# A change to a kernel

A Trainium2 kernel in raw Bass. Each change is traced through the code before it is run; then its result is given, and at the end why.

## The inputs

From the reference program:

~~~python
kernel_name = 'mk_dlrm_tower_d1_rec_r8_f699b3'
~~~

The reference program's inputs, by name, type and shape:

~~~text
dense_ctx: float32 [2048, 16]
ids: int32 [2048, 27]
tbl_0: float32 [125000, 128]
tbl_1: float32 [12500, 128]
tbl_2: float32 [12500, 128]
tbl_3: float32 [1000, 128]
tbl_4: float32 [12500, 128]
tbl_5: float32 [1000, 128]
tbl_6: float32 [12500, 128]
tbl_7: float32 [1000, 128]
tbl_8: float32 [1000, 128]
tbl_9: float32 [12500, 128]
tbl_10: float32 [1250, 128]
tbl_11: float32 [1000, 128]
tbl_12: float32 [12500, 128]
tbl_13: float32 [1000, 128]
tbl_14: float32 [1000, 128]
tbl_15: float32 [1000, 128]
tbl_16: float32 [1250, 128]
tbl_17: float32 [12500, 128]
tbl_18: float32 [1250, 128]
tbl_19: float32 [12500, 128]
tbl_20: float32 [12500, 128]
tbl_21: float32 [1250, 128]
tbl_22: float32 [1000, 128]
tbl_23: float32 [1000, 128]
tbl_24: float32 [1000, 128]
tbl_25: float32 [1000, 128]
tbl_26: float32 [1000, 128]
W_top1: float32 [367, 512]
b_top1: float32 [512]
W_top2: float32 [512, 256]
b_top2: float32 [256]
W_top3: float32 [256, 1]
~~~

## The kernel

This version passes the check below.

~~~python
from contextlib import ExitStack
import numpy as np
import concourse.bass as bass
from concourse import mybir
F32 = mybir.dt.float32
F32R = mybir.dt.float32r
I32 = mybir.dt.int32
ALU = mybir.AluOpType
ACT = mybir.ActivationFunctionType
P = 128
BATCH = 2048
NF = 27
DIM = 128
DENSE = 16
HID1, HID2 = 512, 256
M1, M2 = HID1 // P, HID2 // P
TILES = 2
PAIR = TILES * P
PAIRS = BATCH // PAIR
LAST = PAIRS - 1
VOCAB_ONEHOT = 1000
ROWS = 125
ROWS_PER = VOCAB_ONEHOT // ROWS
ONEHOT = [3, 5, 7, 8, 11, 13, 14, 15, 22, 23, 26]
GATHERED = [f for f in range(NF) if f not in ONEHOT]
NG, NO = len(GATHERED), len(ONEHOT)
SLOT_FEATURE = GATHERED + ONEHOT
ONEHOT_RING = 3
SETS = [list(range(NO // 2)), list(range(NO // 2, NO))]
HELD = max(len(features) for features in SETS)
LOOKUPS = [(0, 0, 2), (1, 0, 1), (1, 1, 2), (0, 2, 2), (1, 3, 2), (0, 4, 2), (1, 5, 2), (0, 6, 2), (1, 7, 1)]
IDS_SLOTS = 5
EMB_BANKS = 3
TURNS_A_BANK = 4
TURN_BANKS = -(-NG // TURNS_A_BANK)
def list_lookups():
    out, pieces = [], 0
    for group, p0, pairs in LOOKUPS:
        for k in SETS[group]:
            out.append((p0, k, p0, pairs, pieces))
            pieces += pairs
    return out
LOOKUP_LIST = list_lookups()
def cycle_lookups(p):
    return [i for i, lookup in enumerate(LOOKUP_LIST) if lookup[0] == p]
def turns_ahead(p, at):
    banks = [(t, n) for t in range(TILES if p == 0 else 1) for n in range(TURN_BANKS)]
    n = at - (len(cycle_lookups(p)) - len(banks))
    return banks[n:n + 1] if n >= 0 else []
def list_banks():
    out = []
    for p in range(PAIRS):
        for at, i in enumerate(cycle_lookups(p)):
            out += [("turn", p * TILES + t, n) for t, n in turns_ahead(p, at)]
            out.append(("look", i))
        if p > 0:
            out += [("turn", p * TILES + 1, n) for n in range(TURN_BANKS)]
    return out
BANK_LIST = list_banks()
BANK_INDEX = {bank: i for i, bank in enumerate(BANK_LIST)}
HALVES, ABREAST = 2, 2
QUARTERS = HALVES * ABREAST
GROUPS = P // QUARTERS
GRAM_COLS = ABREAST * NF
HALF_ROWS = P // HALVES
GRAM_PART = HALF_ROWS + GRAM_COLS
GROUPS_A_BANK = 8
GRAM_BANKS = 2
TILE_GRAMS = GROUPS // GROUPS_A_BANK
PAIR_GRAMS = TILES * TILE_GRAMS
RUN = TILES * GROUPS
SHIFTS = 14
FIRSTS = NF - 1
STEP_FIRSTS = (9, 9, 8)
STEPS = len(STEP_FIRSTS)
DENSE_PART = 0
DENSE_AT = 32
STORE_ROWS = 32
PAD = STORE_ROWS - NF
DRAM_ROWS = NF + 2 * PAD
MLP_CHUNKS = M1 + TILES
LAST_CHUNKS = M1 + 1
STAGES = 4
NQ = P
QUAD = 1
DENSE_COLUMN = (STEPS - 1) * P + DENSE_PART
def product_place(first, shift):
    step = min(first // STEP_FIRSTS[0], STEPS - 1)
    place = (shift - 1) * STEP_FIRSTS[step] + first - step * STEP_FIRSTS[0]
    if step == STEPS - 1:
        place += DENSE
    return step, place
def folded_pairs():
    seen, out = set(), []
    for first in range(FIRSTS):
        for shift in range(1, SHIFTS + 1):
            row, other = divmod(first * NF + first + shift, NF)
            pair = frozenset((row, other))
            if pair in seen:
                continue
            seen.add(pair)
            step, place = product_place(first, shift)
            slot = row if place >= row else row - NF
            out.append((step * P + place - slot, slot, other))
    assert len(out) == NF * (NF - 1) // 2
    return out
def build(nc, dense_t, ids_rows, ids_onehot, gathered_tables, onehot_tables, w1, w2, w3, b1, b2, out):
    with ExitStack() as ctx:
        def sb(name, shape, dt=F32):
            return ctx.enter_context(nc.sbuf_tensor(name, shape, dt))
        def sem(name):
            return ctx.enter_context(nc.semaphore(name))
        def bank(name):
            return ctx.enter_context(nc.psum_tensor(name, [P, 512], F32))
        idx = sb("idx", [P, PAIRS, TILES * NG], I32)
        ids_b = sb("ids_b", [P, IDS_SLOTS, TILES * PAIR], I32)
        rows = sb("rows", [P, TILES, NG, DIM])
        emb = sb("emb", [P, TILES, P, NF])
        gram = sb("gram", [P, ABREAST, NF, RUN])
        z = sb("z", [P, STEPS, PAIR])
        table_hi = sb("table_hi", [P, NO, ROWS_PER, DIM], F32R)
        table_lo = sb("table_lo", [P, NO, ROWS_PER, DIM], F32R)
        onehot = sb("onehot", [P, ONEHOT_RING, ROWS_PER * PAIR], F32R)
        ident = sb("ident", [P, P])
        w1_sb = sb("w1_sb", [P, STEPS, HID1])
        w2_sb = sb("w2_sb", [P, M1, HID2])
        columns = sb("columns", [P, M2 + M1 + M2])
        w3_sb = columns[:, 0:M2]
        b1_sb = columns[:, M2:M2 + M1]
        b2_sb = columns[:, M2 + M1:]
        rows23 = sb("rows23", [P, 2, HID2])
        b2_row, w3_row = rows23[:, 0, :], rows23[:, 1, :]
        dense = sb("dense", [P, 2, PAIR])
        held = sb("held", [P, HELD, PAIR])
        h1 = sb("h1", [P, M1, PAIR])
        y = sb("y", [P, 2, TILES])
        last_row = dense[0:1, 0, 0:P]
        row_id_i = z[:, STEPS - 1, 0:ROWS_PER].bitcast(I32)
        products = nc.dram_tensor("products", (2, DRAM_ROWS, NF, QUARTERS, RUN), F32)
        last_products = nc.dram_tensor("last_products", (TILES, DRAM_ROWS, NF, QUARTERS, GROUPS), F32)
        part = ROWS_PER * DIM
        gram_flat = gram[:, :, :, :].rearrange("p s j g -> p (s j g)")
        stages = [gram_flat[0:ROWS, k * part:(k + 1) * part] for k in range(STAGES - 1)]
        stages.append(h1[0:ROWS, :, :].rearrange("p m b -> p (m b)"))
        first_ids_i = rows23[0:NO, :, :].rearrange("k p b -> k (p b)").bitcast(I32)
        first_ids = table_lo[0:NO, NO - 1, 0:2 * PAIR // DIM, :].rearrange("k j d -> k (j d)")
        picks = sb("picks", [NO, NO], F32R)
        emb_ps = [bank(f"emb_ps{i}") for i in range(EMB_BANKS)]
        gram_ps = [bank(f"gram_ps{i}") for i in range(GRAM_BANKS)]
        mlp_ps = [bank(f"mlp_ps{i}") for i in range(2)]
        row_id = bank("row_id")
        spread_ps = mlp_ps
        rows_ps = spread_ps[(NO - 2) % len(spread_ps)]
        row_ps = row_id[0:1, P:2 * P]
        last1_ps = [emb_ps[0], emb_ps[1], emb_ps[2], gram_ps[0]]
        last2_ps = [gram_ps[1], mlp_ps[0]]
        HALF_TABLE = part // GRAM_BANKS
        idx_loaded = [sem(f"idx_loaded{i}") for i in range(2)]
        ids_first = sem("ids_first")
        ids_first_f = sem("ids_first_f")
        picks_placed = sem("picks_placed")
        ids_spread = sem("ids_spread")
        ids_loaded = [sem(f"ids_loaded{i}") for i in range(IDS_SLOTS)]
        table_loaded = [sem(f"table_loaded{i}") for i in range(NO)]
        weights_loaded = sem("weights_loaded")
        dense_loaded = [sem(f"dense_loaded{i}") for i in range(2)]
        dense_placed = sem("dense_placed")
        held_taken = sem("held_taken")
        held_placed = sem("held_placed")
        gathered = [[sem(f"gathered{t}_{i}") for i in range(TURN_BANKS)] for t in range(TILES)]
        ident_steps = sem("ident_steps")
        table_rounded = sem("table_rounded")
        table_shown = sem("table_shown")
        table_split = sem("table_split")
        numbered = sem("numbered")
        onehot_ready = sem("onehot_ready")
        onehot_read = sem("onehot_read")
        turned = sem("turned")
        emb_taken = sem("emb_taken")
        gram_full = sem("gram_full")
        gram_taken = sem("gram_taken")
        products_out = sem("products_out")
        z_loaded = sem("z_loaded")
        last_z_loaded = [[sem(f"last_z_loaded{t}_{s}") for s in range(STEPS)] for t in range(TILES)]
        last_products_out = [sem(f"last_products_out{t}") for t in range(TILES)]
        mlp_full = sem("mlp_full")
        mlp_taken = sem("mlp_taken")
        columns_loaded = sem("columns_loaded")
        rows_spread = sem("rows_spread")
        rows_placed = sem("rows_placed")
        biased = sem("biased")
        scored = sem("scored")
        row_turned = sem("row_turned")
        row_taken = sem("row_taken")
        y_stored = [sem(f"y_stored{i}") for i in range(2)]
        Z_LOADS = STEPS
        TABLE_PARTS = ((0, 120), (120, ROWS))
        def step_places(step):
            first = DENSE if step == STEPS - 1 else 0
            return first, first + STEP_FIRSTS[step] * SHIFTS
        def stored_rows(q):
            half, s = divmod(q, ABREAST)
            row = half * HALF_ROWS + s * NF
            pad = PAD if q == QUARTERS - 1 else 0
            return row - pad, row - pad + STORE_ROWS, PAD - pad
        def turn_bank(n):
            return n * TURNS_A_BANK, min(TURNS_A_BANK, NG - n * TURNS_A_BANK)
        def turns_before(p, t, n=0):
            return (p * TILES + t) * TURN_BANKS + n
        def pieces_by(i):
            return LOOKUP_LIST[i][4] + LOOKUP_LIST[i][3]
        def tile_end(p, t):
            last = BANK_INDEX[("turn", p * TILES + t, TURN_BANKS - 1)]
            looks = [BANK_INDEX[("look", i)] for i, lookup in enumerate(LOOKUP_LIST) if lookup[0] == p]
            return max([last] + looks) + 1
        def store_position(engine, t, q):
            row, end, to = stored_rows(q)
            engine.dma_start(last_products[t, to:to + STORE_ROWS, :, q, :],
                             gram[row:end, q % ABREAST, :, t * GROUPS:(t + 1) * GROUPS]
                             ).then_inc(last_products_out[t], 16)
        block = ctx.enter_context(nc.Block())
        @block.sync
        def _(sp):
            def load_ids(i):
                _, k, p0, pairs, _ = LOOKUP_LIST[i]
                if i - NO >= IDS_SLOTS:
                    sp.wait_ge(onehot_ready, pieces_by(i - IDS_SLOTS))
                slot = (i - NO) % IDS_SLOTS
                width = pairs * PAIR
                sp.dma_start(ids_b[:, slot, 0:width], ids_onehot[k:k + 1, p0 * PAIR:p0 * PAIR + width]
                             .rearrange("k b -> (k b)").partition_broadcast(P)).then_inc(ids_loaded[slot], 16)
            def lookups_of(p):
                return [i for i, lookup in enumerate(LOOKUP_LIST) if lookup[0] == p]
            def load_dense(p):
                if p >= 2:
                    sp.wait_ge(dense_placed, p - 1)
                sp.dma_start(dense[DENSE_AT:DENSE_AT + DENSE, p % 2, :], dense_t[:, p * PAIR:(p + 1) * PAIR]
                             ).then_inc(dense_loaded[p % 2], 16)
            def load_table(n):
                if n >= STAGES:
                    sp.wait_ge(table_split, (n - STAGES + 1) * GRAM_BANKS)
                table = onehot_tables[n].rearrange("(p j) d -> p (j d)", j=ROWS_PER)
                for p0, p1 in TABLE_PARTS:
                    sp.dma_start(stages[n % STAGES][p0:p1, :], table[p0:p1, :]).then_inc(table_loaded[n], 16)
            def store_products(p):
                sp.wait_ge(gram_taken, (p + 1) * PAIR_GRAMS)
                for q in range(QUARTERS):
                    row, end, to = stored_rows(q)
                    sp.dma_start(products[p % 2, to:to + STORE_ROWS, :, q, :], gram[row:end, q % ABREAST, :, :]
                                 ).then_inc(products_out, 16)
            def entries(p, step):
                first = step * STEP_FIRSTS[0]
                offset = ((p % 2 * DRAM_ROWS + PAD) * NF + first * (NF + 1) + 1) * PAIR
                return bass.AP(products, offset, [[PAIR, SHIFTS], [(NF + 1) * PAIR, STEP_FIRSTS[step]], [1, PAIR]])
            def store_tile(t):
                sp.wait_ge(gram_taken, LAST * PAIR_GRAMS + (t + 1) * TILE_GRAMS)
                for q in range(QUARTERS if t == 0 else QUARTERS // 2):
                    store_position(sp, t, q)
            def tile_entries(t, step):
                first = step * STEP_FIRSTS[0]
                offset = ((t * DRAM_ROWS + PAD) * NF + first * (NF + 1) + 1) * P
                return bass.AP(last_products, offset, [[P, SHIFTS], [(NF + 1) * P, STEP_FIRSTS[step]], [1, P]])
            def load_tile_z(t):
                sp.wait_ge(mlp_full, (LAST - 1) * MLP_CHUNKS + M1)
                sp.wait_ge(last_products_out[t], QUARTERS * 16)
                c0 = t * P
                for step in range(STEPS):
                    first, end = step_places(step)
                    sp.dma_start(z[first:end, step, c0:c0 + P], tile_entries(t, step)
                                 ).then_inc(last_z_loaded[t][step], 16)
            def load_z(p):
                if p > 0:
                    sp.wait_ge(mlp_full, (p - 1) * MLP_CHUNKS + M1)
                sp.wait_ge(products_out, (p + 1) * QUARTERS * 16)
                for step in range(STEPS):
                    first, end = step_places(step)
                    sp.dma_start(z[first:end, step, :], entries(p, step)).then_inc(z_loaded, 16)
            def store_y(p):
                sp.wait_ge(scored, (p + 1) * TILES)
                sp.dma_start(out[p * PAIR:(p + 1) * PAIR, :].rearrange("(s t) o -> s (t o)", t=TILES), y[:, p % 2, :]
                             ).then_inc(y_stored[p % 2], 16)
            def store_tile_y(t):
                first = LAST * PAIR + t * P
                if t == TILES - 1:
                    sp.wait_ge(row_taken, 1)
                    sp.dma_start(out[first:first + P, :].rearrange("n o -> o n"), last_row
                                 ).then_inc(y_stored[LAST % 2], 16)
                else:
                    sp.wait_ge(scored, LAST * TILES + t + 1)
                    sp.dma_start(out[first:first + P, :], y[:, LAST % 2, t:t + 1]).then_inc(y_stored[LAST % 2], 16)
            sp.dma_start(idx[:, 0, :], ids_rows[0, :, :]).then_inc(idx_loaded[0], 16)
            sp.dma_start(first_ids_i, ids_onehot[:, 0:2 * PAIR]).then_inc(ids_first, 16)
            for n in range(NO):
                load_table(n)
                if n == STAGES:
                    sp.dma_start(idx[:, 1:PAIRS, :], ids_rows[1:PAIRS, :, :].rearrange("a p f -> p a f")
                                 ).then_inc(idx_loaded[1], 16)
                if n == STAGES - 1:
                    for dst, src in ((w3_sb, w3), (b1_sb, b1), (b2_sb, b2)):
                        sp.dma_start(dst, src).then_inc(columns_loaded, 16)
            for dst, src in ((w1_sb[:], w1), (w2_sb[:], w2)):
                sp.dma_start(dst, src).then_inc(weights_loaded, 16)
            load_dense(0)
            load_dense(1)
            for i in lookups_of(1)[:IDS_SLOTS]:
                load_ids(i)
            for p in range(PAIRS):
                if p > 0:
                    for i in lookups_of(p)[IDS_SLOTS:]:
                        load_ids(i)
                    store_products(p - 1)
                    load_z(p - 1)
                    if p + 1 < PAIRS:
                        load_dense(p + 1)
                if 0 < p < LAST:
                    for i in lookups_of(p + 1)[:IDS_SLOTS]:
                        load_ids(i)
                if 0 < p < PAIRS - 1:
                    store_y(p - 1)
            store_tile(0)
            load_tile_z(0)
            store_tile(1)
            load_tile_z(1)
            store_y(LAST - 1)
            for t in range(TILES):
                store_tile_y(t)
            for par in range(2):
                sp.wait_ge(y_stored[par], 16 * (PAIRS // 2 + (TILES - 1 if par == LAST % 2 else 0)))
        @block.gpsimd
        def _(pool):
            nc.gpsimd.memset(ident[:], 0.0).then_inc(ident_steps, 1)
            nc.gpsimd.iota(row_id_i[:], pattern=[[1, ROWS_PER]], base=0,
                           channel_multiplier=ROWS_PER).then_inc(ident_steps, 1)
            pool.wait_ge(ident_steps, 2)
            nc.gpsimd.affine_select(out=ident[:], in_=ident[:], compare_op=ALU.not_equal, fill=1.0,
                                    base=0, pattern=[[-1, P]], channel_multiplier=1).then_inc(ident_steps, 1)
            def lookups_done(p, n):
                looks = cycle_lookups(p)
                pool.wait_ge(onehot_read, pieces_by(looks[n - 1]))
            def keep_back(p, t, f):
                n = f // TURNS_A_BANK
                if p > 0 and f % TURNS_A_BANK == 0:
                    pool.wait_ge(turned, turns_before(p - 1, t, n + 1))
                if p == 0:
                    if (t, f) == (0, 12):
                        lookups_done(0, 1)
                    elif (t, f) == (1, 0):
                        lookups_done(0, 2)
                    elif (t, f) == (1, 8):
                        lookups_done(0, 3)
                elif p == 1:
                    if (t, f) == (0, 8):
                        lookups_done(0, NO - 4)
                    elif (t, f) == (1, 0):
                        lookups_done(0, NO - 1)
                    elif (t, f) == (1, 8):
                        pool.wait_ge(gram_full, TILE_GRAMS)
                else:
                    chunk = (p - 2) * MLP_CHUNKS
                    grams = (p - 1) * PAIR_GRAMS
                    if (t, f) == (0, 0):
                        lookups_done(p - 1, 3)
                    elif (t, f) == (0, 2):
                        lookups_done(p - 1, 4)
                    elif (t, f) == (0, 8):
                        lookups_done(p - 1, len(cycle_lookups(p - 1)))
                    elif (t, f) == (0, 10):
                        pool.wait_ge(mlp_full, chunk + M1 // 2)
                    elif (t, f) == (0, 12):
                        pool.wait_ge(mlp_full, chunk + M1)
                    elif (t, f) == (1, 2):
                        pool.wait_ge(gram_full, grams + TILE_GRAMS)
                    elif (t, f) == (1, 4):
                        pool.wait_ge(mlp_full, chunk + M1 + TILES)
                    elif (t, f) == (1, 6):
                        pool.wait_ge(gram_full, grams + TILE_GRAMS + TILE_GRAMS // 2)
                    elif (t, f) == (1, 10):
                        pool.wait_ge(gram_full, grams + PAIR_GRAMS)
                    elif (t, f) == (1, 14):
                        lookups_done(p, 1)
            for p in range(PAIRS):
                if p < 2:
                    pool.wait_ge(idx_loaded[p], 16)
                for t in range(TILES):
                    for n in range(TURN_BANKS):
                        first, size = turn_bank(n)
                        for f in range(first, first + size):
                            if f % 2 == 0:
                                keep_back(p, t, f)
                            col = t * NG + f
                            pool.indirect_dma_start(
                                out=rows[:, t, f, :], out_offset=None, in_=gathered_tables[f],
                                in_offset=bass.IndirectOffsetOnAxis(ap=idx[:, p, col:col + 1], axis=0),
                            ).then_inc(gathered[t][n], 16)
        @block.tensor
        def _(pe):
            def free_emb_bank(bank):
                b = BANK_INDEX[bank]
                if b >= EMB_BANKS:
                    pe.wait_ge(emb_taken, b - EMB_BANKS + 1)
                return emb_ps[b % EMB_BANKS]
            def look_up(i):
                _, k, p0, pairs, piece = LOOKUP_LIST[i]
                ps = free_emb_bank(("look", i))
                if i < NO:
                    pe.wait_ge(table_split, (k + 1) * GRAM_BANKS)
                chunks = ROWS_PER // pairs
                width = pairs * PAIR
                for part in range(pairs):
                    pe.wait_ge(onehot_ready, piece + part + 1)
                    columns = onehot[0:ROWS, (piece + part) % ONEHOT_RING, :].rearrange("p (j b) -> p j b", b=width)
                    for c in range(chunks):
                        j = part * chunks + c
                        nc.tensor.matmul(ps[:, 0:width], table_hi[0:ROWS, k, j, :], columns[:, c, :],
                                         start=j == 0, stop=False)
                        last = nc.tensor.matmul(ps[:, 0:width], table_lo[0:ROWS, k, j, :], columns[:, c, :],
                                                start=False, stop=j == ROWS_PER - 1)
                    last.then_inc(onehot_read, 1)
            def turn(p, t, n):
                ps = free_emb_bank(("turn", p * TILES + t, n))
                first, size = turn_bank(n)
                pe.wait_ge(gathered[t][n], (p + 1) * 16 * size)
                for f in range(size):
                    last = nc.tensor.transpose(ps[:, f * P:(f + 1) * P], rows[:, t, first + f, :], ident[:])
                last.then_inc(turned, 1)
            def gram_products(p, t):
                pe.wait_ge(emb_taken, tile_end(p, t))
                for i in range(TILE_GRAMS):
                    a = p * PAIR_GRAMS + t * TILE_GRAMS + i
                    if a >= GRAM_BANKS:
                        pe.wait_ge(gram_taken, a - GRAM_BANKS + 1)
                    ps = gram_ps[a % GRAM_BANKS]
                    for b in range(GROUPS_A_BANK):
                        group = i * GROUPS_A_BANK + b
                        for half in range(HALVES):
                            first = group * QUARTERS + half * ABREAST
                            samples = emb[:, t, first:first + ABREAST, :].rearrange("d s f -> d (s f)")
                            last = nc.tensor.matmul(
                                ps[half * HALF_ROWS:half * HALF_ROWS + GRAM_COLS, b * GRAM_COLS:(b + 1) * GRAM_COLS],
                                samples, samples, start=True, stop=True)
                    last.then_inc(gram_full, 1)
            def layer1(p, m):
                pe.wait_ge(dense_placed, p + 1)
                if m >= 2:
                    pe.wait_ge(mlp_taken, p * M1 + m - 1)
                elif p > 0:
                    pe.wait_ge(scored, (p - 1) * TILES + m + 1)
                ps = mlp_ps[m % 2]
                for s in range(STEPS):
                    k = P if s == STEPS - 1 else STEP_FIRSTS[s] * SHIFTS
                    last = nc.tensor.matmul(ps[:, 0:PAIR], w1_sb[0:k, s, m * P:(m + 1) * P], z[0:k, s, :],
                                            start=s == 0, stop=s == STEPS - 1)
                last.then_inc(mlp_full, 1)
            def layer2(p):
                pe.wait_ge(mlp_taken, p * M1 + M1)
                for t in range(TILES):
                    for k in range(M1):
                        last = nc.tensor.matmul(mlp_ps[t][:, 0:HID2], h1[:, k, t * P:(t + 1) * P], w2_sb[:, k, :],
                                                start=k == 0, stop=k == M1 - 1)
                    last.then_inc(mlp_full, 1)
            def last_layers(t):
                c0, c1 = t * P, (t + 1) * P
                pe.wait_ge(dense_placed, PAIRS)
                if t == 0:
                    pe.wait_ge(gram_taken, PAIRS * PAIR_GRAMS)
                else:
                    pe.wait_ge(mlp_taken, (LAST + t) * M1)
                for s in range(STEPS):
                    pe.wait_ge(last_z_loaded[t][s], 16)
                    k = P if s == STEPS - 1 else STEP_FIRSTS[s] * SHIFTS
                    for m in range(M1):
                        last = nc.tensor.matmul(last1_ps[m][:, 0:P], w1_sb[0:k, s, m * P:(m + 1) * P], z[0:k, s, c0:c1],
                                                start=s == 0, stop=s == STEPS - 1)
                        if s == STEPS - 1:
                            last.then_inc(mlp_full, 1)
                if t > 0:
                    pe.wait_ge(scored, (LAST - 1) * TILES + 1)
                ps = last2_ps[t][:, 0:HID2]
                nc.tensor.matmul(ps, ident[:], b2_row, start=True, stop=False)
                for k in range(M1):
                    pe.wait_ge(mlp_taken, (LAST + t) * M1 + k + 1)
                    last = nc.tensor.matmul(ps, h1[:, k, c0:c1], w2_sb[:, k, :], start=False, stop=k == M1 - 1)
                last.then_inc(mlp_full, 1)
            def spread_rows():
                pe.wait_ge(columns_loaded, 3 * 16)
                for n, column in enumerate((b2_sb, w3_sb)):
                    for m in range(M2):
                        c0 = n * HID2 + m * P
                        last = nc.tensor.matmul(rows_ps[:, c0:c0 + P], column[:, m:m + 1].broadcast_to([P, P]),
                                                ident[:], start=True, stop=True)
                last.then_inc(rows_spread, 1)
            def spread_ids(k):
                width = LOOKUP_LIST[k][3] * PAIR
                nc.tensor.matmul(spread_ps[k % len(spread_ps)][:, 0:width],
                                 picks[:, k:k + 1].broadcast_to([NO, P]), first_ids[:, 0:width],
                                 start=True, stop=True).then_inc(ids_spread, 1)
            pe.wait_ge(picks_placed, 1)
            pe.wait_ge(ids_first_f, 1)
            for k in range(len(spread_ps)):
                spread_ids(k)
            for p in range(PAIRS):
                for at, i in enumerate(cycle_lookups(p)):
                    for t, n in turns_ahead(p, at):
                        turn(p, t, n)
                    look_up(i)
                    if i + len(spread_ps) < NO:
                        spread_ids(i + len(spread_ps))
                    elif i == NO - 2:
                        spread_rows()
                if p > 0:
                    if p == 1:
                        pe.wait_ge(weights_loaded, 2 * 16)
                        pe.wait_ge(rows_placed, 1)
                    pe.wait_ge(z_loaded, p * Z_LOADS * 16)
                    for m in range(M1):
                        layer1(p - 1, m)
                        turn(p, 1, m)
                        if p == LAST and m == M1 // 2 - 1:
                            gram_products(p, 0)
                if p < LAST:
                    gram_products(p, 0)
                if 0 < p < LAST:
                    layer2(p - 1)
                gram_products(p, 1)
            layer2(LAST - 1)
            for t in range(TILES):
                last_layers(t)
            pe.wait_ge(scored, PAIRS * TILES)
            nc.tensor.matmul(row_ps, y[:, LAST % 2, TILES - 1:TILES], ident[:], start=True, stop=True
                             ).then_inc(row_turned, 1)
        @block.vector
        def _(dve):
            def make_onehot(i, part):
                _, k, p0, pairs, piece = LOOKUP_LIST[i]
                width = pairs * PAIR
                chunks = ROWS_PER // pairs
                if i < NO:
                    dve.wait_ge(ids_spread, k + 1)
                    ids, row = spread_ps[k % len(spread_ps)][0:ROWS, 0:width], row_id_i
                else:
                    slot = (i - NO) % IDS_SLOTS
                    dve.wait_ge(ids_loaded[slot], ((i - NO) // IDS_SLOTS + 1) * 16)
                    ids, row = ids_b[0:ROWS, slot, 0:width], row_id
                seq = piece + part
                if seq >= ONEHOT_RING:
                    dve.wait_ge(onehot_read, seq - ONEHOT_RING + 1)
                operands = [ids.unsqueeze(1).broadcast_to([ROWS, chunks, width]),
                            row[0:ROWS, part * chunks:(part + 1) * chunks].unsqueeze(2).broadcast_to(
                                [ROWS, chunks, width])]
                if i < NO:
                    operands.reverse()
                nc.vector.tensor_tensor(
                    onehot[0:ROWS, seq % ONEHOT_RING, :].rearrange("p (j b) -> p j b", b=width),
                    *operands, ALU.is_equal).then_inc(onehot_ready, 1)
            dve.wait_ge(ids_first, 16)
            nc.vector.tensor_copy(first_ids, first_ids_i).then_inc(ids_first_f, 1)
            dve.wait_ge(ident_steps, 2)
            nc.vector.tensor_copy(row_id[:, 0:ROWS_PER], row_id_i[:]).then_inc(numbered, 1)
            dve.wait_ge(numbered, 1)
            for n in range(NO):
                parts = LOOKUP_LIST[n][3]
                first = parts if n == 0 else 1
                for part in range(first):
                    make_onehot(n, part)
                dve.wait_ge(table_loaded[n], 16 * len(TABLE_PARTS))
                for i in range(GRAM_BANKS):
                    dve.wait_ge(table_shown, n * GRAM_BANKS + i + 1)
                    c0 = i * HALF_TABLE
                    nc.vector.tensor_tensor(
                        table_lo[0:ROWS, n, :, :].rearrange("p j d -> p (j d)")[:, c0:c0 + HALF_TABLE],
                        stages[n % STAGES][:, c0:c0 + HALF_TABLE], gram_ps[i][0:ROWS, 0:HALF_TABLE],
                        ALU.subtract).then_inc(table_split, 1)
                for part in range(first, parts):
                    make_onehot(n, part)
            def score(p, t):
                n = p * TILES + t
                if p == LAST:
                    dve.wait_ge(mlp_full, LAST * MLP_CHUNKS + (t + 1) * LAST_CHUNKS)
                    ps = last2_ps[t][:, 0:HID2]
                else:
                    dve.wait_ge(mlp_full, p * MLP_CHUNKS + t + M1 + 1)
                    ps = mlp_ps[t][:, 0:HID2]
                    nc.vector.tensor_tensor(ps, ps, b2_row, ALU.add).then_inc(biased, 1)
                    dve.wait_ge(biased, n + 1)
                if p >= 2:
                    dve.wait_ge(y_stored[p % 2], p // 2 * 16)
                nc.vector.scalar_tensor_tensor(ps, ps, 0.0, w3_row, ALU.max, ALU.mult,
                                               accum_out=y[:, p % 2, t:t + 1]).then_inc(scored, 1)
            for p in range(1, PAIRS):
                pieces = [(i, part) for i, lookup in enumerate(LOOKUP_LIST) if lookup[0] == p
                          for part in range(lookup[3])]
                for i, part in pieces[:ONEHOT_RING]:
                    make_onehot(i, part)
                if p == 2:
                    dve.wait_ge(rows_placed, 1)
                if p >= 2:
                    for t in range(TILES):
                        score(p - 2, t)
                for i, part in pieces[ONEHOT_RING:]:
                    make_onehot(i, part)
            for p in (LAST - 1, LAST):
                for t in range(TILES):
                    score(p, t)
        @block.scalar
        def _(act):
            def round_table(n):
                act.wait_ge(table_loaded[n], 16 * len(TABLE_PARTS))
                rounded = table_hi[0:ROWS, n, :, :].rearrange("p j d -> p (j d)")
                nc.scalar.copy(rounded, stages[n % STAGES]).then_inc(table_rounded, 1)
            def show_table(n):
                rounded = table_hi[0:ROWS, n, :, :].rearrange("p j d -> p (j d)")
                act.wait_ge(table_rounded, n + 1)
                for i in range(GRAM_BANKS):
                    if n > 0:
                        act.wait_ge(table_split, (n - 1) * GRAM_BANKS + i + 1)
                    c0 = i * HALF_TABLE
                    nc.scalar.copy(gram_ps[i][0:ROWS, 0:HALF_TABLE], rounded[:, c0:c0 + HALF_TABLE].bitcast(F32)
                                   ).then_inc(table_shown, 1)
            def take_lookup(i):
                _, k, _, pairs, _ = LOOKUP_LIST[i]
                act.wait_ge(onehot_read, pieces_by(i))
                ps = emb_ps[BANK_INDEX[("look", i)] % EMB_BANKS]
                if pairs == 2:
                    nc.scalar.copy(held[:, k if k < len(SETS[0]) else k - len(SETS[0]), :], ps[:, PAIR:2 * PAIR]).then_inc(held_taken, 1)
                nc.scalar.copy(emb[:, :, :, NG + k], ps[:, 0:PAIR].rearrange("d (t b) -> d t b", t=TILES)
                               ).then_inc(emb_taken, 1)
            def place_held(p):
                for n, (group, p0, pairs) in enumerate(LOOKUPS):
                    if p0 == p - 1 and pairs == 2:
                        act.wait_ge(held_taken, sum((pairs - 1) * len(SETS[g]) for g, _, pairs in LOOKUPS[:n + 1]))
                        slot, size = NG + SETS[group][0], len(SETS[group])
                        nc.scalar.copy(emb[:, :, :, slot:slot + size].rearrange("d t b f -> d (t b) f"),
                                       held[:, 0:size, :].rearrange("d f b -> d b f")).then_inc(held_placed, 1)
                        act.wait_ge(held_placed, sum(pairs - 1 for _, _, pairs in LOOKUPS[:n + 1]))
            def take_turned(p, t, n):
                act.wait_ge(turned, turns_before(p, t, n + 1))
                first, size = turn_bank(n)
                ps = emb_ps[BANK_INDEX[("turn", p * TILES + t, n)] % EMB_BANKS]
                nc.scalar.copy(emb[:, t, :, first:first + size],
                               ps[:, 0:size * P].rearrange("d (f b) -> d b f", f=size)).then_inc(emb_taken, 1)
            def take_gram(p, t):
                if t == 0 and p > 0:
                    act.wait_ge(products_out, p * QUARTERS * 16)
                for i in range(TILE_GRAMS):
                    a = p * PAIR_GRAMS + t * TILE_GRAMS + i
                    act.wait_ge(gram_full, a + 1)
                    g0 = t * GROUPS + i * GROUPS_A_BANK
                    nc.scalar.copy(
                        gram[0:GRAM_PART, :, :, g0:g0 + GROUPS_A_BANK].rearrange("r s j g -> r (s j) g"),
                        gram_ps[a % GRAM_BANKS][0:GRAM_PART, 0:GROUPS_A_BANK * GRAM_COLS].rearrange(
                            "r (g c) -> r c g", c=GRAM_COLS)).then_inc(gram_taken, 1)
            def take_layer1(chunk, m):
                act.wait_ge(mlp_full, chunk + m + 1)
                samples = mlp_ps[m % 2][:, 0:PAIR].rearrange("p (r t g) -> p t g r", r=QUARTERS // TILES, t=TILES)
                placed = h1[:, m, :].rearrange("p (t g r) -> p t g r", t=TILES, r=QUARTERS // TILES)
                nc.scalar.activation(placed, samples, ACT.Relu, bias=b1_sb[:, m:m + 1]).then_inc(mlp_taken, 1)
            def take_last_layer1(t, m):
                act.wait_ge(mlp_full, LAST * MLP_CHUNKS + t * LAST_CHUNKS + m + 1)
                samples = last1_ps[m][:, 0:P].rearrange("p (q g) -> p g q", q=QUARTERS)
                placed = h1[:, m, t * P:(t + 1) * P].rearrange("p (g q) -> p g q", q=QUARTERS)
                nc.scalar.activation(placed, samples, ACT.Relu, bias=b1_sb[:, m:m + 1]).then_inc(mlp_taken, 1)
            def place_dense(p):
                act.wait_ge(dense_loaded[p % 2], (p // 2 + 1) * 16)
                spans = [(0, PAIR)] if p < LAST else [(t * P, (t + 1) * P) for t in range(TILES)]
                for c0, c1 in spans:
                    last = nc.scalar.copy(
                        z[DENSE_PART:DENSE_PART + DENSE, STEPS - 1, c0:c1].rearrange("d (q g) -> d q g", q=QUARTERS),
                        dense[DENSE_AT:DENSE_AT + DENSE, p % 2, c0:c1].rearrange("d (g q) -> d q g", q=QUARTERS))
                last.then_inc(dense_placed, 1)
            act.wait_ge(ident_steps, 3)
            nc.scalar.copy(picks[:, :], ident[0:NO, 0:NO]).then_inc(picks_placed, 1)
            ahead = EMB_BANKS + 1
            for n in range(ahead):
                round_table(n)
                if n < 2:
                    show_table(n)
            for p in range(PAIRS):
                place_held(p)
                for at, i in enumerate(cycle_lookups(p)):
                    for t, n in turns_ahead(p, at):
                        take_turned(p, t, n)
                    take_lookup(i)
                    if i == NO - 2:
                        act.wait_ge(rows_spread, 1)
                        nc.scalar.copy(rows23[:, :, :].rearrange("p n h -> p (n h)"), rows_ps[:, :]
                                       ).then_inc(rows_placed, 1)
                    if i + 2 < NO:
                        show_table(i + 2)
                    if i + ahead < NO:
                        round_table(i + ahead)
                chunk = (p - 1) * MLP_CHUNKS
                if p > 0:
                    for m in range(M1):
                        take_layer1(chunk, m)
                        take_turned(p, 1, m)
                        if p == LAST and m == M1 // 2 - 1:
                            take_gram(p, 0)
                if p == 0:
                    act.wait_ge(table_split, NO * GRAM_BANKS)
                if p < LAST:
                    take_gram(p, 0)
                    place_dense(p)
                take_gram(p, 1)
            act.wait_ge(gram_taken, PAIRS * PAIR_GRAMS)
            for q in range(QUARTERS // 2, QUARTERS):
                store_position(act, TILES - 1, q)
            place_dense(LAST)
            for t in range(TILES):
                for m in range(M1):
                    take_last_layer1(t, m)
            act.wait_ge(row_turned, 1)
            nc.scalar.copy(last_row, row_ps).then_inc(row_taken, 1)
def layer1_layout(w):
    laid = np.zeros((STEPS, P, HID1), w.dtype)
    for c, row, other in folded_pairs():
        i, j = sorted((SLOT_FEATURE[row], SLOT_FEATURE[other]))
        n = i * NF - i * (i + 1) // 2 + (j - i - 1)
        laid[c // NQ, (c % NQ) * QUAD + row] = w[n]
    q = DENSE_COLUMN % NQ
    laid[DENSE_COLUMN // NQ, q * QUAD:q * QUAD + DENSE] = w[NF * (NF - 1) // 2:]
    return laid.transpose(1, 0, 2)
def kernel(**inputs):
    import concourse.bacc as bacc
    from concourse.bass_utils import run_bass_kernel_spmd
    a = {k: np.asarray(v) for k, v in inputs.items()}
    ids = a["ids"]
    nc = bacc.Bacc("TRN2", target_bir_lowering=False, num_devices=1)
    arrays = {}
    def dram(name, array):
        arrays[name] = np.ascontiguousarray(array)
        return nc.dram_tensor(name, arrays[name].shape, mybir.dt.from_np(arrays[name].dtype),
                              kind="ExternalInput").ap()
    out = nc.dram_tensor("out", (BATCH, 1), F32, kind="ExternalOutput").ap()
    build(
        nc,
        dram("dense_t", a["dense_ctx"].T),
        dram("ids_rows", ids[:, GATHERED].reshape(PAIRS, TILES, P, NG).transpose(0, 2, 1, 3)
             .reshape(PAIRS, P, TILES * NG)),
        dram("ids_onehot", ids[:, ONEHOT].T),
        [dram(f"tbl_{f}_rows", a[f"tbl_{f}"]) for f in GATHERED],
        [dram(f"tbl_{f}_rows", a[f"tbl_{f}"]) for f in ONEHOT],
        dram("w1", layer1_layout(a["W_top1"])),
        dram("w2", a["W_top2"].reshape(M1, P, HID2).transpose(1, 0, 2)),
        dram("w3", a["W_top3"].reshape(M2, P).T),
        dram("b1", a["b_top1"].reshape(M1, P).T),
        dram("b2", a["b_top2"].reshape(M2, P).T),
        out,
    )
    r = run_bass_kernel_spmd(nc, [arrays], core_ids=[0])
    return r.results[0]["out"]
~~~

## The check

Each version is built for the chip and then run in the instruction-level simulator with its race detector on. The run must end, and the outputs must be finite and agree with the reference within bounds. A version can fail by a data race, a semaphore race, a deadlock, NaN or inf, wrong values, a read of memory that it has not written, or a refusal by the build. The simulator fills memory that was never written with NaN and refuses most reads of bytes that still belong to an earlier tile.

## Change 1, to the kernel above

~~~diff
--- before.py
+++ after.py
@@ -43,6 +43,10 @@
 LOOKUP_LIST = list_lookups()
 def cycle_lookups(p):
     return [i for i, lookup in enumerate(LOOKUP_LIST) if lookup[0] == p]
+def shared_onehot(i):
+    return i < NO and LOOKUP_LIST[i][3] == 2
+def shared_ahead(i):
+    return [k for k in ([0, 1] if i == 0 else [i + 1]) if shared_onehot(k)]
 def turns_ahead(p, at):
     banks = [(t, n) for t in range(TILES if p == 0 else 1) for n in range(TURN_BANKS)]
     n = at - (len(cycle_lookups(p)) - len(banks))
@@ -52,6 +56,7 @@
     for p in range(PAIRS):
         for at, i in enumerate(cycle_lookups(p)):
             out += [("turn", p * TILES + t, n) for t, n in turns_ahead(p, at)]
+            out += [("ids", k) for k in shared_ahead(i)]
             out.append(("look", i))
         if p > 0:
             out += [("turn", p * TILES + 1, n) for n in range(TURN_BANKS)]
@@ -145,6 +150,8 @@
         first_ids_i = rows23[0:NO, :, :].rearrange("k p b -> k (p b)").bitcast(I32)
         first_ids = table_lo[0:NO, NO - 1, 0:2 * PAIR // DIM, :].rearrange("k j d -> k (j d)")
         picks = sb("picks", [NO, NO], F32R)
+        row_cols = sb("row_cols", [P, ROWS_PER + 1])
+        one = row_cols[0:ROWS, ROWS_PER:ROWS_PER + 1]
         emb_ps = [bank(f"emb_ps{i}") for i in range(EMB_BANKS)]
         gram_ps = [bank(f"gram_ps{i}") for i in range(GRAM_BANKS)]
         mlp_ps = [bank(f"mlp_ps{i}") for i in range(2)]
@@ -174,6 +181,9 @@
         table_split = sem("table_split")
         numbered = sem("numbered")
         onehot_ready = sem("onehot_ready")
+        rows_kept = sem("rows_kept")
+        shared_spread = sem("shared_spread")
+        onehot_rest = sem("onehot_rest")
         onehot_read = sem("onehot_read")
         turned = sem("turned")
         emb_taken = sem("emb_taken")
@@ -408,6 +418,8 @@
                 width = pairs * PAIR
                 for part in range(pairs):
                     pe.wait_ge(onehot_ready, piece + part + 1)
+                    if shared_onehot(i) and part == pairs - 1:
+                        pe.wait_ge(onehot_rest, i + 1)
                     columns = onehot[0:ROWS, (piece + part) % ONEHOT_RING, :].rearrange("p (j b) -> p j b", b=width)
                     for c in range(chunks):
                         j = part * chunks + c
@@ -494,6 +506,9 @@
                 nc.tensor.matmul(spread_ps[k % len(spread_ps)][:, 0:width],
                                  picks[:, k:k + 1].broadcast_to([NO, P]), first_ids[:, 0:width],
                                  start=True, stop=True).then_inc(ids_spread, 1)
+            def spread_shared(k):
+                nc.tensor.matmul(free_emb_bank(("ids", k))[:, 0:2 * PAIR], picks[:, k:k + 1].broadcast_to([NO, P]),
+                                 first_ids[:, 0:2 * PAIR], start=True, stop=True).then_inc(shared_spread, 1)
             pe.wait_ge(picks_placed, 1)
             pe.wait_ge(ids_first_f, 1)
             for k in range(len(spread_ps)):
@@ -502,6 +517,8 @@
                 for at, i in enumerate(cycle_lookups(p)):
                     for t, n in turns_ahead(p, at):
                         turn(p, t, n)
+                    for k in shared_ahead(i):
+                        spread_shared(k)
                     look_up(i)
                     if i + len(spread_ps) < NO:
                         spread_ids(i + len(spread_ps))
@@ -544,18 +561,21 @@
                 seq = piece + part
                 if seq >= ONEHOT_RING:
                     dve.wait_ge(onehot_read, seq - ONEHOT_RING + 1)
-                operands = [ids.unsqueeze(1).broadcast_to([ROWS, chunks, width]),
-                            row[0:ROWS, part * chunks:(part + 1) * chunks].unsqueeze(2).broadcast_to(
-                                [ROWS, chunks, width])]
+                own = chunks - 1 if shared_onehot(i) and part == pairs - 1 else chunks
+                operands = [ids.unsqueeze(1).broadcast_to([ROWS, own, width]),
+                            row[0:ROWS, part * chunks:part * chunks + own].unsqueeze(2).broadcast_to(
+                                [ROWS, own, width])]
                 if i < NO:
                     operands.reverse()
                 nc.vector.tensor_tensor(
-                    onehot[0:ROWS, seq % ONEHOT_RING, :].rearrange("p (j b) -> p j b", b=width),
+                    onehot[0:ROWS, seq % ONEHOT_RING, 0:own * width].rearrange("p (j b) -> p j b", b=width),
                     *operands, ALU.is_equal).then_inc(onehot_ready, 1)
             dve.wait_ge(ids_first, 16)
             nc.vector.tensor_copy(first_ids, first_ids_i).then_inc(ids_first_f, 1)
             dve.wait_ge(ident_steps, 2)
             nc.vector.tensor_copy(row_id[:, 0:ROWS_PER], row_id_i[:]).then_inc(numbered, 1)
+            nc.vector.tensor_copy(row_cols[:, 0:ROWS_PER], row_id_i[:])
+            nc.vector.memset(row_cols[:, ROWS_PER:ROWS_PER + 1], 1.0).then_inc(rows_kept, 1)
             dve.wait_ge(numbered, 1)
             for n in range(NO):
                 parts = LOOKUP_LIST[n][3]
@@ -616,6 +636,21 @@
                     c0 = i * HALF_TABLE
                     nc.scalar.copy(gram_ps[i][0:ROWS, 0:HALF_TABLE], rounded[:, c0:c0 + HALF_TABLE].bitcast(F32)
                                    ).then_inc(table_shown, 1)
+            def finish_onehot(i):
+                _, k, _, pairs, piece = LOOKUP_LIST[i]
+                width, seq = pairs * PAIR, piece + pairs - 1
+                if i == 0:
+                    act.wait_ge(rows_kept, 1)
+                act.wait_ge(shared_spread, i + 1)
+                if seq >= ONEHOT_RING:
+                    act.wait_ge(onehot_read, seq - ONEHOT_RING + 1)
+                chunk = onehot[0:ROWS, seq % ONEHOT_RING, ROWS_PER * PAIR - width:]
+                nc.scalar.activation(chunk, emb_ps[BANK_INDEX[("ids", i)] % EMB_BANKS][0:ROWS, 0:width], ACT.Square,
+                                     bias=row_cols[0:ROWS, ROWS_PER - 1:ROWS_PER], scale=-1.0
+                                     ).then_inc(emb_taken, 1)
+                act.wait_ge(emb_taken, BANK_INDEX[("ids", i)] + 1)
+                nc.scalar.activation(chunk, chunk.bitcast(F32), ACT.Relu, bias=one, scale=-1.0
+                                     ).then_inc(onehot_rest, 1)
             def take_lookup(i):
                 _, k, _, pairs, _ = LOOKUP_LIST[i]
                 act.wait_ge(onehot_read, pieces_by(i))
@@ -674,11 +709,16 @@
                 round_table(n)
                 if n < 2:
                     show_table(n)
+                if n == 0:
+                    finish_onehot(0)
             for p in range(PAIRS):
                 place_held(p)
                 for at, i in enumerate(cycle_lookups(p)):
                     for t, n in turns_ahead(p, at):
                         take_turned(p, t, n)
+                    for k in shared_ahead(i):
+                        if k > 0:
+                            finish_onehot(k)
                     take_lookup(i)
                     if i == NO - 2:
                         act.wait_ge(rows_spread, 1)
~~~

### Trace

**Step 1. The hunks, in order.**
- `shared_onehot` and `shared_ahead` pick the lookups whose ids are spread a second time.
- `list_banks` gains `("ids", k)` entries, so every index into `emb_ps` shifts.
- `row_cols` [128, 9] F32 is new in SBUF; `one` is its column 8.
- Semaphores `rows_kept`, `shared_spread` and `onehot_rest` are new.
- `look_up` waits for `onehot_rest` before the last part.
- `spread_shared` writes ids into an `emb_ps` bank; the PE loop calls it before `look_up`.
- `make_onehot` writes `own` chunks instead of `chunks`.
- DVE fills `row_cols`.
- `finish_onehot` on ACT builds the missing chunk; it is called once in the prelude and then inside the lookup loop.

**Step 2. Which lookups, which bank indices.**
NO = 11 and SETS[0] = 0..4, so lookups 0..4 have pairs 2 and 5..10 have pairs 1. `shared_ahead(0)` = [0, 1], then [2], [3], [4]; from i = 4 on it is empty. For i = 10 and above, `i < NO` fails before any indexing, so there is no out-of-range access.
In cycle 0 the turns start at `at` = 3 (11 lookups, 8 banks). The list begins ids0=0, ids1=1, look0=2, ids2=3, look1=4, ids3=5, look2=6, turn0=7, ids4=8, look3=9, turn1=10, look4=11.

PE calls turns, then `spread_shared`, then `look_up`: the same order. ACT runs `finish_onehot(0)` in the prelude, then `take_turned`, `finish_onehot(k)` for k > 0, `take_lookup`. Its increments of `emb_taken` therefore come as 0, 1, 2, 3 and so on, with one increment per entry. Index b matches count b+1 throughout, and `tile_end` uses the shifted index too.

**Step 3. The arithmetic of the moved chunk.**
For pairs 2, width = 512 and chunks = 4. Part 1 has own = 3, so DVE writes columns 0:1536 with rows 4..6. ACT writes `ROWS_PER * PAIR - width:`, which is 1536:2048, chunk c = 3, j = 7.
The bias is column 7 of `row_cols`, that is 8p+7. Square gives (8p+7-id)², and Relu(1 - that) is 1 on equality. Any other integer gives at most 0. Rounding to F32R cannot bring a nonzero square below 1. The selector equals the old `is_equal` result.
Part 0 and the single-pair lookups have own = chunks, so their slice is the whole 0:2048.

**Step 4. Does the second activation read the first one's output safely?**
The Square carries `then_inc(emb_taken, 1)`, and ACT waits `BANK_INDEX[("ids", i)] + 1` before the Relu. Only ACT increments that semaphore, and the earlier increments total exactly the index, so the wait is met by this Square. The read-after-write is closed.

**Step 5. Are `row_cols` bytes written before the read?**
DVE copies columns 0:8 without an increment, then memsets column 8 with `rows_kept`. The Trainium skill's PSUM page says the VectorE queue is strict FIFO, and its vector engine page says the next op waits for the pipe to empty unless it is not held. Can the memset finish while the copy is still in flight? The copy is 8 elements ahead in a single in-order pipe, so the later completion covers it. The source `row_id_i` is ready through `ident_steps` 2, and all 128 partitions are written. ACT waits `rows_kept` once at i = 0; later uses follow on the same queue.

**Step 6. First trips for deadlock.**
PE: spread_ids 0 and 1, spread_shared 0 (bank 0) and 1 (bank 1), with no bank wait; then look0 in bank 2. These need only `picks_placed` and `ids_first_f`.
ACT: picks, round 0, show 0 (no split wait), finish 0: `shared_spread` 1, seq 1, no ring wait. `onehot_rest` = 1. Then round 1, show 1 waits for table 0's split. DVE has made pieces 0 and 1 without ring waits and splits after `table_shown`. No cycle.
i = 0: finish 1 has seq 3 and needs `onehot_read` ≥ 1, which comes from look0 part 0, needing no `onehot_rest`. Look0 part 1 needs `onehot_rest` 1, already given. Then `take_lookup(0)`.
i = 1: ids2 (b = 3) needs `emb_taken` 1; look1 (b = 4) needs 2, from finish 1. Finish 2 has seq 5 and needs `onehot_read` 3, from look1 part 0; that needs table 1's split, shown in the prelude.

**Step 7. Middle and last trips.**
i = 2: ids3 (b = 5) needs `emb_taken` 3, look0 taken; look2 (b = 6) needs 4, finish 2. Finish 3 needs `onehot_read` 5, look2 part 0. Table 2 was shown after `take_lookup(0)`.
i = 3: turn0 (b = 7) needs 5; ids4 (b = 8) needs 6, finish 3; look3 (b = 9) needs 7, look2 taken. ACT takes turn0, then finish 4: seq 9, `onehot_read` ≥ 7, from look3 part 0. Table 3 was shown after `take_lookup(1)`.
i = 4: turn1 needs 8, look4 (b = 11) needs 9, finish 4. Later entries keep distance three with no new kind of wait. Every wait points to earlier ACT work.

**Step 8. Ring overwrites in `onehot`.**
ACT's chunk at seq 3 replaces bytes DVE wrote for seq 0. `onehot_read` ≥ 1 puts the PE read first, and PE had waited for DVE's `onehot_ready`. In the other direction, DVE's seq 4 over ACT's seq 1 waits `onehot_read` ≥ 2, and that matmul followed `onehot_rest` 1. The last ACT chunk, seq 9, is replaced at seq 12 after `onehot_read` 10. DVE and ACT columns are disjoint within one piece.

**Step 9. Does `first_ids` survive until ids4?**
It lies in `table_lo` of feature 10, overwritten by DVE at n = 10. That follows `make_onehot(10, 0)`, which waits `ids_spread` 11. PE issues spread_shared 4 at i = 3, before spread_ids 5, and matmuls complete in program order. Closed.
PSUM: Square reads an `emb_ps` bank after `shared_spread`; PE reuses it only after `emb_taken`. `last1_ps` reuse stands behind the final `gram_taken`.

**Step 10. Legality and space.**
The spread is 512 fp32 columns, exactly one bank, with F32R operands as in `spread_ids`. ACT may read PSUM and write SBUF; both biases are [125, 1] F32, and the chunk is produced as F32R.
SBUF bytes per partition: idx 1024, ids_b 10240, rows 16384, emb 27648, gram 13824, z 3072, tables 90112, onehot 24576, ident 512, w1 6144, w2 4096, columns 32, rows23 2048, dense 2048, held 6144, h1 4096, y 16, picks 44: 212060. With 36 more it is 212096, against about 208 KiB. Small alignment padding still fits. Three more semaphores still fit.

**Step 11. Weighing.**
No fault was found. The riskiest new access is ACT writing the tail of an `onehot` slot that DVE and PE share; `act.wait_ge(onehot_read, seq - ONEHOT_RING + 1)` and PE's wait on `onehot_rest` close it. The remaining doubt is the unincremented `row_cols` copy and the thin space margin. The forecast is a pass.

Verdict before the run: it passes the check (chance of passing: 87 in 100).

### Result

The version passed the check.

## Why change 1 passed

A near version failed with a data race:

~~~text
PsumBankConflict: PSUM bank conflict (core 0): Activation READ(mlp_ps0) and the earlier DVE READ(mlp_ps0) both use PSUM bank 5, partitions 0-31, and nothing orders them: the earlier instruction is DVE instruction #6 and engine Activation is only synchronized with DVE instructions through #4.
Prior Instruction I-3917 : DVE TensorTensor wait:S[ids_spread]>=1 out=[dt.float32r@onehot_set+2048:[[6144, 125], [1, 1536]]] in=[dt.int32@z_set+516:[[768, 125], [1, 3], [0, 512]], dt.float32@mlp_ps0_set:[[512, 125], [0, 3], [1, 512]]] op=AluOpType.is_equal  update:S[onehot_ready]++1
[cut]
~~~

From that version to this one (the hunks that bear on the fault; 2 others are left out):

~~~diff
--- before.py
+++ after.py
@@ -46,4 +46,6 @@
 def shared_onehot(i):
     return i < NO and LOOKUP_LIST[i][3] == 2
+def shared_ahead(i):
+    return [k for k in ([0, 1] if i == 0 else [i + 1]) if shared_onehot(k)]
 def turns_ahead(p, at):
     banks = [(t, n) for t in range(TILES if p == 0 else 1) for n in range(TURN_BANKS)]
@@ -55,4 +57,5 @@
         for at, i in enumerate(cycle_lookups(p)):
             out += [("turn", p * TILES + t, n) for t, n in turns_ahead(p, at)]
+            out += [("ids", k) for k in shared_ahead(i)]
             out.append(("look", i))
         if p > 0:
@@ -504,4 +507,7 @@
                                  picks[:, k:k + 1].broadcast_to([NO, P]), first_ids[:, 0:width],
                                  start=True, stop=True).then_inc(ids_spread, 1)
+            def spread_shared(k):
+                nc.tensor.matmul(free_emb_bank(("ids", k))[:, 0:2 * PAIR], picks[:, k:k + 1].broadcast_to([NO, P]),
+                                 first_ids[:, 0:2 * PAIR], start=True, stop=True).then_inc(shared_spread, 1)
             pe.wait_ge(picks_placed, 1)
             pe.wait_ge(ids_first_f, 1)
@@ -512,4 +518,6 @@
                     for t, n in turns_ahead(p, at):
                         turn(p, t, n)
+                    for k in shared_ahead(i):
+                        spread_shared(k)
                     look_up(i)
                     if i + len(spread_ps) < NO:
@@ -634,12 +642,12 @@
                 if i == 0:
                     act.wait_ge(rows_kept, 1)
-                act.wait_ge(ids_spread, k + 1)
+                act.wait_ge(shared_spread, i + 1)
                 if seq >= ONEHOT_RING:
                     act.wait_ge(onehot_read, seq - ONEHOT_RING + 1)
                 chunk = onehot[0:ROWS, seq % ONEHOT_RING, ROWS_PER * PAIR - width:]
-                nc.scalar.activation(chunk, spread_ps[k % len(spread_ps)][0:ROWS, 0:width], ACT.Square,
+                nc.scalar.activation(chunk, emb_ps[BANK_INDEX[("ids", i)] % EMB_BANKS][0:ROWS, 0:width], ACT.Square,
                                      bias=row_cols[0:ROWS, ROWS_PER - 1:ROWS_PER], scale=-1.0
-                                     ).then_inc(onehot_squared, 1)
-                act.wait_ge(onehot_squared, i + 1)
+                                     ).then_inc(emb_taken, 1)
+                act.wait_ge(emb_taken, BANK_INDEX[("ids", i)] + 1)
                 nc.scalar.activation(chunk, chunk.bitcast(F32), ACT.Relu, bias=one, scale=-1.0
                                      ).then_inc(onehot_rest, 1)
~~~

The easiest place to break is PSUM. ACT needs ids that DVE is also reading in `make_onehot`. The near version's `finish_onehot` squared straight out of `spread_ps[k % len(spread_ps)]`. Its run stopped at ACT's read of `mlp_ps0` against DVE instruction #6, whose `is_equal` reads `mlp_ps0`: both use bank 5, partitions 0-31. ACT was synchronized with DVE only through #4, likely the `row_cols` memset behind `rows_kept`.

The deciding rule is on the Trainium skill's PSUM page and in the message: two engines on one bank and quadrant need an order, read against read included.

Here PE makes a second copy: `spread_shared` writes `free_emb_bank(("ids", k))`, and ACT reads `emb_ps[BANK_INDEX[("ids", i)] % EMB_BANKS]`. DVE's `make_onehot` reads ids only from `mlp_ps` or `ids_b`, and no DVE instruction touches an `emb_ps` bank, so the pair no longer exists.

The remaining partner there is PE. `act.wait_ge(shared_spread, i + 1)` puts its write first, and the Square's increment of `emb_taken` frees the bank. The `("ids", k)` entries in `list_banks` keep that count aligned: ids0, ids1, look0 take 0, 1, 2, in the same order on PE and ACT.

The trace in hindsight. The forecast was right, though the deciding point got one line. Step 9 closes the new PSUM read against PE only; no step asks whether DVE reads that bank too, which is what broke the near version. Step 11 ranks the `onehot` tail as riskiest instead.

Step 6, "These need only `picks_placed` and `ids_first_f`", is false for look0: it also waits `table_split` 2, `onehot_ready` 1 and, for its second part, `onehot_rest` 1. Step 7, "Every wait points to earlier ACT work", is false: finish 4 waits `onehot_read` 7 from PE. Neither makes a cycle.

Bank indices, sequence numbers and the 212096 bytes recount correctly. Step 5 infers that the memset's completion covers the copy; the pass settles this for the checker, and chip behaviour is not run.

To carry over. When an engine is given a share of work whose operand sits in PSUM, check every other engine that reads the same bank and quadrant, not only the writer. If a private copy in another bank is used, check that its entry joins the bank count in the same order on producer and consumer.
